# A change to a kernel

A Trainium2 kernel in raw Bass. Each change is traced through the code before it is run; then its result is given, and at the end why.

## The inputs

From the reference program:

~~~python
kernel_name = 'mk_gnn_preln_d4_gnn_r32_cd4fd2'
~~~

The reference program's inputs, by name, type and shape:

~~~text
x: float32 [3125, 64]
src: int32 [53125]
dst: int32 [53125]
edge_attr_64: float32 [53125, 64]
edge_weight: float32 [53125]
L1_gnn_W: float32 [64, 64]
L1_gnn_b: float32 [64]
L2_gnn_W_self: float32 [64, 64]
L2_gnn_W_neigh: float32 [64, 64]
L3_gnn_msg_W1: float32 [192, 128]
L3_gnn_msg_b1: float32 [128]
L3_gnn_msg_W2: float32 [128, 64]
L3_gnn_msg_b2: float32 [64]
L3_gnn_node_W1: float32 [128, 128]
L3_gnn_node_b1: float32 [128]
L3_gnn_node_W2: float32 [128, 64]
L3_gnn_node_b2: float32 [64]
L3_gnn_ln_scale: float32 [64]
L3_gnn_ln_offset: float32 [64]
~~~

## The kernel

This version passes the check below. Parts that the changes do not touch are left out, as marked.

~~~python
from contextlib import ExitStack
import concourse.bass as bass
from concourse import mybir
F32 = mybir.dt.float32
F16 = mybir.dt.float16
BF16 = mybir.dt.bfloat16
I32 = mybir.dt.int32
ALU = mybir.AluOpType
ACT = mybir.ActivationFunctionType
AX = mybir.AxisListType
N = 3125
E = 53125
D = 64
HID = 128
P = 128
NC = -(-N // P)
NPAD = NC * P
LASTN = N - (NC - 1) * P
T = -(-E // P)
FULL = E // P
TAIL = E - FULL * P
G = 4
Q = 4
IT = T // (G * Q)
ROUNDS = -(-NC // 4)
LAST_GROUP = T // G - 1
LAST_EDGES = E - LAST_GROUP * G * P
EPS = 1e-5
W = 128
assert T == G * Q * IT
WIDE = -(-N // 16) * 16
LAST_ROWS = WIDE - (NC - 1) * P
PAIRS = T // 2
PW = 20
PC = NC * PW
PS = 8
ITB = PAIRS // PS
AW = N - 1 + PW
KC = 20
SUB, KS = 32, 6
SUBS = P // SUB
KD = SUBS * KS
TK = T + KC
LOW = 2048.0
NOWHERE = 4000
NO_KEY = 512
GW = 42
RP = 3 * GW
SPAN = 4 * P
HIGH = -(-N // SPAN)
MADE = (1, 3)
SCALE = 1024.0
GROUPS = T // G
EARLY = 3 * 4 * P + 12
HALVES = (slice(0, 12), slice(12, NC))
PIECES = (slice(0, 7), slice(7, 13), slice(13, 19), slice(19, NC))
BANKS = tuple(slice(4 * k, min(4 * k + 4, NC)) for k in range(ROUNDS))
THR = SUBS * NC
FILLS = 10
IT1 = 12
NB = (T - IT1 * Q * G) // (2 * PS)
T1 = IT1 * Q * G
SC = PS * PW
SS = 16
KEYS = 3224
# ... lines 66 to 68 left out
GP = 125
PASS_DEG, PASS_L0, PASS_L1, PASS_L2, PASS_L3 = 0, 1, 4, 5, 6
NPASS = 7
def general_path(nc, sem, base_row, x, src, dst, edge_attr, edge_weight, w1, b1, w2s, w2n, mw1, mb1, mw2, mb2,
                 nw1, nb1, nw2, nb2, ln_scale, ln_offset, out):
    with ExitStack() as ctx:
        def sb(name, shape, dt=F32):
            return ctx.enter_context(nc.sbuf_tensor(name, shape, dt))
        table = nc.dram_tensor("general_table", [N, D], F32, kind="Internal").ap()
        pr_table = nc.dram_tensor("general_pr_table", [N + W, HID], F32, kind="Internal").ap()
        drel_flat = nc.dram_tensor("general_drel_flat", [T * P], F32, kind="Internal").ap()
# ... lines 80 to 130 left out
        X = sb("general_X", [P, Q, G, 2 * D])
# ... lines 132 to 140 left out
        big = ctx.enter_context(nc.psum_tensor("general_big", [P, 4, 512], F32))
        seg = ctx.enter_context(nc.psum_tensor("general_seg", [P, 4, 512], F32))
# ... lines 143 to 241 left out
            def powers(k):
                pool.wait_ge(rstd_in, k)
                pool.tensor_tensor(st_b[:, :], st_a[:, :], neg_half[0:GP, :], ALU.pow).then_inc(rstd_out, 1)
            def gathers(g):
                pool.wait_ge(table_stored, 16 * (g + 1))
                with pool.Fori(0, IT) as it:
                    for q in range(Q):
                        pool.wait_ge(idx_ready[q], g * IT + it + 1)
                        pool.wait_ge(seg_done[q], 1 + (g + 1) * IT + it)
                        pool.sem_inc(gathers_begun, 1)
                        for j in range(G):
                            pool.indirect_dma_start(
                                out=X[:, q, j, 0:D], out_offset=None, in_=table,
                                in_offset=bass.IndirectOffsetOnAxis(ap=idx[:, q, j:j + 1], axis=0)).then_inc(gathered[q], 16)
# ... lines 256 to 268 left out
        def evacuate_h(act, layer):
            for k in range(ROUNDS):
                chunks = min(4, NC - 4 * k)
                act.wait_ge(ev(f"h_ps_{layer}"), k + 1)
                nc.scalar.copy(h_t[:, 4 * k:4 * k + chunks, :],
                               seg[0:D, k % 4, 0:chunks * GP].rearrange("d (c p) -> d c p", p=GP)).then_inc(ev(f"h_t_{layer}"), 1)
# ... lines 275 to 277 left out
            def copy_idx(n, g, it, q):
                act.wait_ge(seg_done[q], 1 + n)
                nc.scalar.copy(idx[:, q, :], src_i[:, bass.ds(it * (Q * G) + q * G, G)]).then_inc(idx_ready[q], 1)
# ... lines 281 to 334 left out
            def edge_pass(n0, lhs, more=None):
                with pe.Fori(0, IT) as it:
                    for q in range(Q):
                        more(it, q)
                        pe.wait_ge(onehot_ready[q], n0 + it + 1)
                        pe.wait_ge(acc_step, n0 * (Q * G) + it * (Q * G) + (q + 1) * G)
                        for j in range(G):
                            a = lhs(q, j)
                            op = nc.tensor.matmul(seg[0:a.shape[1], q, j * W:(j + 1) * W], a, onehot[:, q, j, :],
                                                  start=True, stop=True)
                        op.then_inc(seg_done[q], 1)
            def wait_rows(g):
                def f(it, q):
                    pe.wait_ge(gathered[q], 16 * G * (g * IT + it + 1))
                return f
            def wait_ow(it, q):
                pe.wait_ge(ev(f"ow_ready{q}"), it + 1)
            def turn_acc(name):
                pe.wait_ge(acc_step, Q * G + turn_acc.passes * T)
                for c in range(NC):
                    op = nc.tensor.transpose(big_nodes[:, c, :], acc_t[:, c:N:NC], ident[0:D, 0:D])
                op.then_inc(ev(name), 1)
            def turn_h(layer):
                pe.wait_ge(ev(f"h_{layer}"), 1)
                for k in range(ROUNDS):
                    if k >= 4:
                        pe.wait_ge(ev(f"h_t_{layer}"), k - 3)
                    for c in range(4 * k, min(4 * k + 4, NC)):
                        op = nc.tensor.transpose(seg[0:D, k % 4, (c % 4) * GP:(c % 4 + 1) * GP], hs[:, c, :], ident[0:GP, 0:GP])
                    op.then_inc(ev(f"h_ps_{layer}"), 1)
# ... lines 365 to 480 left out
        def on_vector(dve):
# ... lines 482 to 484 left out
            def link(op):
                links[0] += 1
                op.then_inc(dve_chain, 1)
                dve.wait_ge(dve_chain, links[0])
            def per_node(v):
                return v[:, :].rearrange("p (c a) -> p c a", a=1).broadcast_to([GP, NC, D])
            def per_feature(v):
                return v[0:GP, :].rearrange("p (a d) -> p a d", a=1).broadcast_to([GP, NC, D])
            def invsqrt():
                pows[0] += 1
                dve.wait_ge(rstd_out, pows[0])
            def normalize(dst_, src_):
                link(dve.tensor_reduce(st_a[:, :], src_, AX.X, ALU.add))
                link(dve.tensor_scalar(st_c[:, :], st_a[:, :], 1.0 / D, None, ALU.mult))
                link(dve.tensor_tensor(dst_, src_, per_node(st_c), ALU.subtract))
                link(dve.tensor_tensor(tmp[:, :, :], dst_, dst_, ALU.mult))
                link(dve.tensor_reduce(st_c[:, :], tmp[:, :, :], AX.X, ALU.add))
                dve.tensor_scalar(st_a[:, :], st_c[:, :], 1.0 / D, EPS, ALU.mult, ALU.add).then_inc(rstd_in, 1)
                invsqrt()
                link(dve.tensor_tensor(dst_, dst_, per_node(st_b), ALU.mult))
            def pre_ln():
                normalize(hs[:, :, :], xs[:, :, :])
                link(dve.tensor_scalar(hs[:, :, :], hs[:, :, :], 0.0, None, ALU.max))
            def clear_acc():
                link(dve.memset(acc_t[:, :], 0.0))
            def edge_pass(n, weighted=False, acc=acc_t, rows=D, l3=False):
                with dve.Fori(0, IT) as it:
# ... lines 512 to 525 left out
                    for q in range(Q):
                        base = it * (Q * G) + q * G
                        bank = q % 2 if l3 else q
                        _, nodes = nc.values_load_multi_w_load_instructions(
                            base_row[0:1, bass.ds(base, G)], engines=[dve.engine], min_val=0, max_val=N - 1,
                            skip_runtime_bounds_check_because="dst holds node numbers")
                        dve.wait_ge(seg_done[q], 1 + n * IT + it + 1)
                        for j in range(G):
                            dve.wait_ge(acc_step, Q * G + n * T + base + j)
                            window = acc[:, bass.ds(nodes[j], W)]
                            dve.tensor_tensor(window, window, seg[0:rows, bank, j * W:(j + 1) * W], ALU.add).then_inc(acc_step, 1)
            dve.wait_ge(ld_edges, 9 * 16)
            dve.tensor_copy(src_t[:, :, :], raw_src[:, :, :]).then_inc(ev("src_t_ready"), 1)
# ... lines 539 to 628 left out
def dense_path(nc, sem, base_row, pair_row, x, src, dst, edge_attr, edge_weight, w1, b1, w2s, w2n, mw1, mb1, mw2, mb2,
               nw1, nb1, nw2, nb2, ln_scale, ln_offset, out):
    with ExitStack() as ctx:
        def sb(name, shape, dt=F32):
            return ctx.enter_context(nc.sbuf_tensor(name, shape, dt))
        table = nc.dram_tensor("table", [NPAD, D], F32, kind="Internal").ap()
        pr_table = nc.dram_tensor("pr_table", [NPAD, 3 * HID], BF16, kind="Internal").ap()
        table_nodes = table.rearrange("(c p) d -> p c d", p=P)
        drel_flat = nc.dram_tensor("drel_flat", [T * P], F32, kind="Internal").ap()
        A = sb("A", [P, NC, AW], F16)
        a_words = A[:, :, :].rearrange("p s d -> p (s d)").bitcast(F32)
        carved = {"prep": 0, "l3": 0}
        def carve(phase, n):
            at = carved[phase]
            carved[phase] = at + n
            assert at + n <= NC * AW // 2
            return a_words[:, at:at + n]
# ... lines 646 to 661 left out
        row_of = sb("row_of", [P, 1])
        iota_8 = sb("iota_8", [P, P, 8], F16)
        iota_r = sb("iota_r", [P, PC], F16)
        chunk_start = sb("chunk_start", [P, NC])
# ... lines 666 to 720 left out
        X = carve("l3", Q * G * 2 * D).rearrange("p (q j d) -> p q j d", q=Q, j=G)
# ... lines 722 to 756 left out
        spill = nc.dram_tensor("spilled_adjacency", [P, NC - SS, AW], F16, kind="Internal").ap()
        place = [0]
        def carve1(n):
            at = place[0]
            place[0] = at + n
            assert at + n <= (NC - SS) * AW // 2
            return spilled_words[:, at:at + n]
# ... lines 764 to 771 left out
        big = ctx.enter_context(nc.psum_tensor("big", [P, 4, 512], F32))
        seg = ctx.enter_context(nc.psum_tensor("seg", [P, 4, 512], F32))
# ... lines 774 to 780 left out
        window_built, window_kept = sem("window_built"), sem("window_kept")
# ... lines 782 to 804 left out
        def round_nodes(n, k):
            return big[:, (n * ROUNDS + k) % 4, :].rearrange("p (c k d) -> p c k d", k=2, d=D)
# ... lines 807 to 809 left out
        def pr_round(k):
            chunks = min(4, NC - 4 * k)
            return big[:, k % 4, 0:chunks * HID].rearrange("p (c h) -> p c h", h=HID)
        def per_node(v):
            return v[:, :].rearrange("p (c a) -> p c a", a=1).broadcast_to([P, NC, D])
        def load_nodes(eng, row, at, n, top):
            _, v = nc.values_load_multi_w_load_instructions(
                row[0:1, bass.ds(at, n)], engines=[eng.engine], min_val=0, max_val=top,
                skip_runtime_bounds_check_because="node or tile numbers, bounded where they were made")
            return v
        def load_rows(eng, raw, flat):
            raw = raw.rearrange("p (c e) -> p c e", e=P)
            eng.dma_start(raw[:, 0:3, :], flat[0:3 * P * P].rearrange("(c p e) -> p c e", p=P, e=P)).then_inc(ld_edges, 16)
            eng.dma_start(raw[0:FULL - 3 * P, 3, :], flat[3 * P * P:FULL * P].rearrange("(p e) -> p e", e=P)).then_inc(ld_edges, 16)
            eng.dma_start(raw[FULL - 3 * P:T - 3 * P, 3, 0:TAIL], flat[FULL * P:E].rearrange("(p e) -> p e", p=1)).then_inc(ld_edges, 16)
# ... lines 825 to 839 left out
        def early_done(eng):
            eng.wait_ge(ld_edges, 13 * 16)
            eng.wait_ge(bases_loaded, 8 * 16)
            eng.wait_ge(ld_x, 32)
            eng.wait_ge(ld_w, 16 * 4)
            eng.wait_ge(fills, FILLS)
# ... lines 846 to 891 left out
            def load_keys(made_before, tile, u):
                sp.wait_ge(senders_ready, made_before + 1)
                sp.dma_start(keys[:, u, :], src[bass.ds(tile * P, P)].partition_broadcast(P)).then_inc(keys_loaded[u], 16)
# ... lines 895 to 923 left out
        def pad_edges(pool):
# ... lines 925 to 935 left out
            for tile, pattern, per_partition in (
                    (starts, [[SUB, THR]], 0), (iota_p[:, :], [[1, 1]], 1), (iota_8[:, :, :], [[1, P], [0, 8]], 0),
                    (iota_43[:, :], [[1, 1]], 43), (iota_r[:, :], [[1, PC]], 0), (chunk_start[:, :], [[P, NC]], 0)):
                pool.iota(tile, pattern, base=0, channel_multiplier=per_partition,
# ... lines 940 to 944 left out
            def pool_link(op):
                pool_links[0] += 1
                op.then_inc(pool_chain, 1)
                pool.wait_ge(pool_chain, pool_links[0])
# ... lines 949 to 961 left out
            def rows_summed(it, q):
                pool.wait_ge(seg_done[q], 1 + it)
            def rows_transposed(it, q):
                pool.wait_ge(transposed[q % 2], 1 + 2 * it + q // 2)
# ... lines 966 to 986 left out
            pool.sem_inc(ev("w_parts_ready"), 1)
# ... lines 988 to 990 left out
            def chunk_distance(c):
                firsts = load_nodes(pool, first_row, c * SUBS, SUBS, T)
                pool.wait_ge(hot_d_ready, c)
                for u in range(SUBS):
                    pool.tensor_tensor(rel[:, u * KS:(u + 1) * KS], dst_c[:, bass.ds(firsts[u], KS)],
                                       chunk_start[:, bass.ds(c, 1)].broadcast_to([P, KS]), ALU.subtract).then_inc(ev("rel_ready"), 1)
                pool.wait_ge(hot_d_used, c)
                for u in range(SUBS):
                    pool.tensor_copy(w_near[:, u * KS:(u + 1) * KS, :], w_parts[:, bass.ds(firsts[u], KS), :]).then_inc(ev("w_near_ready"), 1)
# ... lines 1000 to 1007 left out
            def one_step(it, s, first, last):
                for lag, f in stages:
                    if first <= s - lag < last:
                        f(it + (s - lag) // Q, (s - lag) % Q)
            for s in range(peeled * Q):
                one_step(0, s, 0, GROUPS)
            with eng.Fori(peeled, IT) as it:
                for s in range(Q):
                    one_step(it, s, -longest, Q)
            for s in range(longest):
                one_step(IT, s, -longest, 0)
        def copy_idx(it, q):
            nc.scalar.copy(idx[:, q, :], src_i[:, bass.ds(it * (Q * G) + q * G, G)]).then_inc(idx_ready[q], 1)
        def on_scalar(act):
            for free in x_t_ready + hid_ready + msg_ready:
                act.sem_inc(free, 1)
            act.sem_inc(window_kept, 4)
            act.wait_ge(ld_edges, 13 * 16)
            nc.scalar.copy(dst_t, raw_dst).then_inc(ev("dst_t_ready"), 1)
            act.wait_ge(ev("src_lo_ready"), 1)
            nc.scalar.copy(key_l_t, src_lo).then_inc(ev("key_l_t_ready"), 1)
            nc.scalar.copy(src_t, raw_src).then_inc(ev("src_t_ready"), 1)
            for n, b, t in ((5, 4, drel[:, :]), (6, 6, wcol[:, :])):
                act.wait_ge(ev("cols_ps"), n)
                nc.scalar.copy(t, banks[b][:, 0:TK]).then_inc(ev("edge_cols"), 1)
            act.wait_ge(ev("w2_ps"), 1)
            nc.scalar.copy(w2_t[:, :], banks[7][:, 0:D]).then_inc(ev("edge_cols"), 1)
            act.wait_ge(ev("centred0"), 1)
            nc.scalar.activation(cur[:, :, :], total, ACT.Square).then_inc(ev("squares0"), 1)
            act.wait_ge(ev("edges_cleared"), 1)
            def keep_windows(it, degrees):
                bases = load_nodes(act, pair_row, it * PS, PS, N - 1)
                for k in range(PS):
                    act.wait_ge(window_built, it * PS + (PS + 1 + k))
                    act.wait_ge(window_kept, it * PS + (k + 4))
                    nc.scalar.copy(A[:, :, bass.ds(bases[k], PW)],
                                   big[:, k % 4, 0:PC].rearrange("p (s d) -> p s d", d=PW)).then_inc(window_kept, 1)
                    if degrees and k == PS - 2:
                        act.wait_ge(hot_d_used, it)
                        nc.scalar.copy(deg[:, bass.ds(it - 1, 1), :], seg[:, 0:1, 0:4]).then_inc(ev("deg_kept"), 1)
            keep_windows(0, False)
            with act.Fori(1, ITB) as it:
                keep_windows(it, True)
            act.wait_ge(ev("w_parts_ready"), 1)
            nc.scalar.copy(src_i[:, :], banks[5][:, 0:TK]).then_inc(ev("src_kept"), 1)
            def copy_sums(n):
                for k in range(ROUNDS):
                    cols = min(4 * P, WIDE - 4 * k * P)
                    act.wait_ge(ev("sums_ps"), n * ROUNDS + k + 1)
                    if n * ROUNDS + k >= 2:
                        act.wait_ge(ev("sums_nodes"), n * ROUNDS + k - 1)
                    nc.scalar.activation(sums_t[:, k % 2, 0:cols], seg[:, 2 + k % 2, 0:cols], ACT.Copy,
                                         scale=part_scale[:, 0:1]).then_inc(ev("sums_t"), 1)
            for n in range(3):
                copy_sums(n)
            act.wait_ge(ev("src_kept"), 1)
            for q in range(Q):
                copy_idx(0, q)
            for k in range(ROUNDS):
                n = min(4, NC - 4 * k) * P
                act.wait_ge(ev("conv1_ps"), k + 1)
                nc.scalar.copy(acc_t[:, 4 * k * P:4 * k * P + n], seg[0:D, k % 2, 0:n]).then_inc(ev("conv1_t"), 1)
            def next_idx1(it, q):
                act.wait_ge(seg_done[q], 1 + it)
                copy_idx(it, q)
            def keep_block(b, buf, more):
                if not (isinstance(b, int) and b < 2):
                    act.wait_ge(ev("applied"), b - 1)
                for k in range(PS):
                    act.wait_ge(window_built, b * PS + (ITB * PS + PS + 1 + k))
                    nc.scalar.copy(stage1[:, buf, :, k * PW:(k + 1) * PW],
                                   big[:, k % 4, 0:PC].rearrange("p (s d) -> p s d", d=PW)).then_inc(window_kept, 1)
                    if k % 2:
                        more(b, k // 2)
            def idx_behind(b, q):
                if q:
                    if not (isinstance(b, int) and (b < 2 or b - 1 >= IT1)):
                        next_idx1(b - 1, q - 1)
                elif not (isinstance(b, int) and b < 3):
                    next_idx1(b - 2, Q - 1)
            for b in range(4):
                keep_block(b, b % 2, idx_behind)
            with act.Fori(2, NB // 2 - 1) as bb:
                for u in range(2):
                    keep_block(bb * 2 + u, u, idx_behind)
            for b in range(NB - 2, NB):
                keep_block(b, b % 2, idx_behind)
            for q in range(Q):
                act.wait_ge(seg_done[q], 1 + IT1)
                copy_idx(0, q)
            copy_sums(3)
            for k in range(ROUNDS):
                n = min(4, NC - 4 * k) * P
                act.wait_ge(ev("h_ps_L2"), k + 1)
                if k >= 2:
                    act.wait_ge(ev("turn2_used"), k - 1)
                nc.scalar.copy(turn2_ring[:, k % 2, 0:n], seg[:, k % 2, 0:n]).then_inc(ev("h_t_L2"), 1)
            for k in range(ROUNDS):
                n = min(4, NC - 4 * k) * P
                act.wait_ge(ev("h_ps_L3"), k + 1)
                nc.scalar.copy(h_t[:, 4 * k * P:4 * k * P + n], seg[D:2 * D, k % 4, 0:n]).then_inc(ev("h_t_L3"), 1)
            def pr_cols(k):
                return slice(4 * k, min(4 * k + 4, NC))
            for k in range(ROUNDS + 1):
                if k < ROUNDS:
                    act.wait_ge(ev("pr_ps"), k + 1)
                    nc.scalar.copy(pr_parts[:, pr_cols(k), 0, :], pr_round(k)).then_inc(ev("pr_high"), 1)
                if k:
                    act.wait_ge(ev("pr_copied"), k)
                    nc.scalar.copy(pr_parts[:, pr_cols(k - 1), 1, :], pr_rest[:, pr_cols(k - 1), :]).then_inc(ev("pr_middle"), 1)
            act.wait_ge(ld_l3, 15 * 16)
            def next_idx(it, q):
                if isinstance(it, int) and it == 0:
                    return
                act.wait_ge(transposed[q % 2], 1 + 2 * it + q // 2)
                copy_idx(it, q)
            def copy_rows(it, q):
                r, k = q % 2, it * 2 + q // 2
                act.wait_ge(transposed[r], k + 3)
                act.wait_ge(hid_done[r], k + 2)
                nc.scalar.copy(x_t[:, r, :], big[:, r, :]).then_inc(x_t_ready[r], 1)
            def hidden(it, q):
                r, k = q % 2, it * 2 + q // 2
                act.wait_ge(hid_done[r], k + 3)
                act.wait_ge(msg_done[r], k + 1)
                nc.scalar.activation(hid_t[:, r, :], big[:, 2 + r, :], ACT.Relu, bias=mb1_sb).then_inc(hid_ready[r], 1)
            def message(it, q):
                r, k = q % 2, it * 2 + q // 2
                act.wait_ge(msg_done[r], k + 2)
                if q >= 2:
                    act.wait_ge(seg_done[q - 2], 2 + IT1 + it)
                else:
                    act.wait_ge(seg_done[q + 2], 1 + IT1 + it)
                nc.scalar.activation(msg[:, r, :, :], seg[:, 2 + r, 0:G * D].rearrange("p (j d) -> p j d", d=D),
                                     ACT.Relu).then_inc(msg_ready[r], 1)
            steps(act, [(0, next_idx), (3, copy_rows), (4, hidden), (5, message)])
            for k in range(ROUNDS):
                n = min(4, NC - 4 * k) * P
                act.wait_ge(ev("y1_ps"), k + 1)
                if k >= 2:
                    act.wait_ge(ev("y1_used"), k - 1)
                nc.scalar.activation(y1_t[:, k % 2, 0:n], seg[:, k % 4, 0:n], ACT.Relu, bias=nb1_sb).then_inc(ev("y1_ready"), 1)
        def on_tensor(pe):
            for free in seg_done + hid_done + msg_done:
                pe.sem_inc(free, 1)
            for free in hid_done:
                pe.sem_inc(free, 1)
            pe.sem_inc(rows_made, 2)
            pe.sem_inc(window_built, PS)
            for free in transposed:
                pe.sem_inc(free, 2)
            pe.wait_ge(fills, FILLS)
            def turn_rows0(b, t, name):
                pe.wait_ge(ev(name + "_ready"), 1)
                for c in range(4):
                    op = nc.tensor.transpose(banks[b][:, c * P:(c + 1) * P], t[:, c * P:(c + 1) * P], ident[:, :])
                op.then_inc(ev("cols_ps"), 1)
            turn_rows0(0, dst_t, "dst_t")
            turn_rows0(1, key_r_t, "key_r_t")
            turn_rows0(2, key_l_t, "key_l_t")
            turn_rows0(3, key_b_t, "key_b_t")
            pe.wait_ge(ev("below_ready"), 1)
            for c in range(4):
                op = nc.tensor.matmul(banks[7][0:1, P:P + THR], ones[:, :], below[:, c * THR:(c + 1) * THR], start=(c == 0), stop=(c == 3))
            op.then_inc(ev("counts_ps"), 1)
            turn_rows0(4, drel_t, "drel_t")
            for c in range(4):
                op = nc.tensor.transpose(banks[6][:, c * P:(c + 1) * P], raw_w[:, c * P:(c + 1) * P], ident[:, :])
            op.then_inc(ev("cols_ps"), 1)
            turn_rows0(5, src_t, "src_t")
            pe.wait_ge(ld_w, 16 * 4)
            pe.wait_ge(ev("ranges_ready"), 1)
            nc.tensor.transpose(banks[7][:, 0:D], w2_cat[:, :], ident[0:D, 0:D]).then_inc(ev("w2_ps"), 1)
            pe.wait_ge(ev("edge_cols"), 3)
            pe.wait_ge(ev("keys_ready"), 1)
            def windows(it, degrees):
                for k in range(PS):
                    h = k // 4
                    if k % 4 == 0:
                        pe.wait_ge(lanes_ready, it * 2 + (h + 1))
                    pe.wait_ge(hot_r_ready, it * PS + (k + 1))
                    pe.wait_ge(window_kept, it * PS + (k + 1))
                    for j in range(2):
                        nc.tensor.matmul(big[:, k % 4, 0:PC], hot_l[:, h, :, (2 * k + j) % 8], hot_r[:, 2 * (k % 4) + j, :],
                                         start=(j == 0), stop=(j == 1))
                    last = 2 * k - 1 if k else 15
                    nc.tensor.matmul(big[:, k % 4, 0:PC].rearrange("p (s d) -> p s d", d=PW)[:, :, 0], hot_l[:, last // 8, :, last % 8],
                                     hot_b[:, h, :, k % 4], start=False, stop=True, skip_group_check=True).then_inc(window_built, 1)
                    if degrees and k == PS - 3:
                        pe.wait_ge(hot_d_ready, it)
                        pe.wait_ge(ev("w_near_ready"), it * SUBS)
                        pe.wait_ge(ev("deg_kept"), it - 1)
                        for u in range(SUBS):
                            for t in range(u * KS, (u + 1) * KS):
                                op = nc.tensor.matmul(seg[u * SUB:(u + 1) * SUB, 0, 0:4], hot_d[:, :, t], w_near[:, t, :],
                                                      start=(t == u * KS), stop=(t == (u + 1) * KS - 1))
                        op.then_inc(hot_d_used, 1)
            windows(0, False)
            with pe.Fori(1, ITB) as it:
                windows(it, True)
            pe.wait_ge(window_kept, PAIRS + 4)
            def dense_sums(n):
                parts = x_parts[n % 2 if n < 3 else 0]
                pieces = PIECES if n in (0, 3) else BANKS
                earlier = [0, len(PIECES), len(PIECES) + ROUNDS, len(PIECES) + 2 * ROUNDS][n]
                def turn_round(k):
                    pe.wait_ge(ev("sums_t"), n * ROUNDS + k + 1)
                    if n * ROUNDS + k >= 4:
                        pe.wait_ge(ev("sums_read"), n * ROUNDS + k - 3)
                    for c in range(4 * k, min(4 * k + 4, NC)):
                        wide = min(P, WIDE - c * P)
                        op = nc.tensor.transpose(big[0:wide, (n * ROUNDS + k) % 4, (c % 4) * P:(c % 4 + 1) * P],
                                                 sums_t[:, k % 2, (c % 4) * P:(c % 4) * P + wide], ident[:, :])
                    op.then_inc(ev("sums_nodes"), 1)
                for k in range(ROUNDS):
                    cols = min(4 * P, WIDE - 4 * k * P)
                    if n * ROUNDS + k >= 2:
                        pe.wait_ge(ev("sums_t"), n * ROUNDS + k - 1)
                    for s in range(NC):
                        if 0 < k < ROUNDS - 1 and s == 8:
                            turn_round(k - 1)
                        if k == 0:
                            for i, piece in enumerate(pieces):
                                if s == piece.start:
                                    pe.wait_ge(ev("parts_ready"), earlier + i + 1)
                        if n == 3 and s == SS:
                            pe.wait_ge(ev(f"reloaded{k}"), 16)
                        op = nc.tensor.matmul(seg[:, 2 + k % 2, 0:cols], parts[:, s, :, :], A[:, s, 4 * k * P:4 * k * P + cols],
                                              start=(s == 0), stop=(s == NC - 1))
                    op.then_inc(ev("sums_ps"), 1)
                turn_round(ROUNDS - 2)
                turn_round(ROUNDS - 1)
            for n in range(3):
                dense_sums(n)
            pe.wait_ge(ev("conv1_in"), 1)
            pe.wait_ge(ev("src_kept"), 1)
            for k in range(ROUNDS):
                if k >= 2:
                    pe.wait_ge(ev("conv1_t"), k - 1)
                for c in range(4 * k, min(4 * k + 4, NC)):
                    op = nc.tensor.transpose(seg[0:D, k % 2, (c % 4) * P:(c % 4 + 1) * P], cur[:, c, :], ident[:, :])
                op.then_inc(ev("conv1_ps"), 1)
            pe.wait_ge(ev("conv1_t"), ROUNDS)
            def weigh_pairs(b, q):
                it = b + ITB
                for k in (2 * q, 2 * q + 1):
                    h = k // 4
                    if k % 4 == 0:
                        pe.wait_ge(lanes_ready, it * 2 + (h + 1))
                    pe.wait_ge(hot_r_ready, it * PS + (k + 1))
                    pe.wait_ge(window_kept, it * PS + (k + 1))
                    for j in range(2):
                        for m in range(2):
                            op = nc.tensor.matmul(big[:, k % 4, 0:PC], hot_l1[:, h, m, :, (2 * k + j) % 8], hot_r1[:, 2 * (k % 4) + j, :],
                                                  start=(j == 0 and m == 0), stop=(j == 1 and m == 1))
                    op.then_inc(window_built, 1)
            def apply_block(b, buf, q):
                if q == 0:
                    pe.wait_ge(window_kept, (b + ITB) * PS + (PS + 4))
                    if not (isinstance(b, int) and b == 0):
                        pe.wait_ge(acc_step, b * 12 - 11)
                for s in range(PIECES[q].start, PIECES[q].stop):
                    op = nc.tensor.matmul(seg[0:D, 2 + buf, 0:SC], cur[:, s, :], stage1[:, buf, s, :],
                                          start=(s == 0), stop=(s == NC - 1))
                if q == Q - 1:
                    op.then_inc(ev("applied"), 1)
            def group_sums(it, q):
                pe.wait_ge(gathered[q], (it + 1) * (16 * G))
                pe.wait_ge(onehot_ready[q], it + 1)
                pe.wait_ge(acc_step, it * 12 + (1 + (2, 3, 8, 13)[q]))
                for j in range(G):
                    op = nc.tensor.matmul(seg[0:D, q % 2, 0:GW], rows1[:, q, j, :], onehot1[:, q, j, :],
                                          start=(j == 0), stop=(j == G - 1))
                op.then_inc(seg_done[q], 1)
            for q in range(Q):
                weigh_pairs(0, q)
            for q in range(Q):
                weigh_pairs(1, q)
                apply_block(0, 0, q)
            with pe.Fori(1, NB // 2) as bb:
                for u in range(2):
                    for q in range(Q):
                        weigh_pairs(bb * 2 + u, q)
                        apply_block(bb * 2 + (u - 1), (u + 1) % 2, q)
                        group_sums(bb * 2 + (u - 2), q)
            for q in range(Q):
                apply_block(NB - 1, (NB - 1) % 2, q)
            pe.wait_ge(acc_step, Q + SUMS1)
            for c in range(NC):
                op = nc.tensor.matmul(big_nodes[:, c, :], acc_t[:, c * P:(c + 1) * P], w1_sb[:, :], start=True, stop=True)
                if c % 8 == 7 or c == NC - 1:
                    op.then_inc(ev("conv1_out"), 1)
            dense_sums(3)
            pe.wait_ge(ev("nb_ready"), 1)
            for k in range(ROUNDS + 1):
                if k < ROUNDS:
                    if k >= 2:
                        pe.wait_ge(ev("h_t_L2"), k - 1)
                    for c in range(4 * k, min(4 * k + 4, NC)):
                        op = nc.tensor.transpose(seg[:, k % 2, (c % 4) * P:(c % 4 + 1) * P], h_nb[:, c, :], ident[:, :])
                    op.then_inc(ev("h_ps_L2"), 1)
                if k >= 1:
                    pe.wait_ge(ev("h_t_L2"), k)
                    for c in range(4 * k - 4, min(4 * k, NC)):
                        op = nc.tensor.matmul(big_nodes[:, c, :], turn2_ring[:, (k - 1) % 2, (c % 4) * P:(c % 4 + 1) * P], w2_t[:, :],
                                              start=True, stop=True)
                    op.then_inc(ev("turn2_used"), 1)
            pe.wait_ge(ev("h_L3"), 1)
            for k in range(ROUNDS):
                if k >= 4:
                    pe.wait_ge(ev("h_t_L3"), k - 3)
                for c in range(4 * k, min(4 * k + 4, NC)):
                    op = nc.tensor.transpose(seg[:, k % 4, (c % 4) * P:(c % 4 + 1) * P], h_nb[:, c, :], ident[:, :])
                op.then_inc(ev("h_ps_L3"), 1)
            pe.wait_ge(ev("mw1_r_loaded"), 16)
            for k in range(ROUNDS):
                pe.wait_ge(ev("h_t_L3"), k + 1)
                if k >= 4:
                    pe.wait_ge(ev("pr_copied"), k - 3)
                for c in range(4 * k, min(4 * k + 4, NC)):
                    op = nc.tensor.matmul(big[:, k % 4, (c % 4) * HID:(c % 4 + 1) * HID], h_t[:, c * P:(c + 1) * P], mw1_r, start=True, stop=True)
                op.then_inc(ev("pr_ps"), 1)
            pe.wait_ge(ev("pr_copied"), ROUNDS)
            pe.wait_ge(ld_l3, 15 * 16)
            pe.wait_ge(ev("mb2_ready"), 1)
            def make_rows(it, q):
                if q not in MADE:
                    return
                u = q // 2
                pe.wait_ge(senders_ready, it * 2 + (u + 3))
                pe.wait_ge(rows_chosen, it * 2 + (u + 1))
                nc.tensor.matmul(made, hot_high[:, u, :], others, start=True, stop=False)
                for m in (1, 2, 3, 0):
                    held = h_parts[:, :, m::4, :]
                    for k in range(2):
                        op = nc.tensor.matmul(made[:, 0:held.shape[2] * D], hot_low[:, u, m, :], held[:, k, :, :],
                                              start=False, stop=(m == 0 and k == 1))
                op.then_inc(rows_made, 1)
            def turn_rows(it, q):
                r, k = q % 2, it * 2 + q // 2
                if q in MADE:
                    pe.wait_ge(gathered[q], it * (16 * G - 16) + (16 * G * IT1 + 16 * G - 16))
                    pe.wait_ge(rows_chosen, it * 2 + (q // 2 + 2))
                else:
                    pe.wait_ge(gathered[q], (it + (IT1 + 1)) * (16 * G))
                pe.wait_ge(edges_loaded[q], (it + 1) * 16)
                pe.wait_ge(x_t_ready[r], k + 1)
                for j in range(G):
                    op = nc.tensor.transpose(big[:, r, j * P:(j + 1) * P], X[:, q, j, :], ident[:, :])
                op.then_inc(transposed[r], 1)
            def hidden_sums(it, q):
                r, k = q % 2, it * 2 + q // 2
                pe.wait_ge(x_t_ready[r], k + 2)
                pe.wait_ge(hid_ready[r], k + 1)
                pe.wait_ge(onehot_t_ready[q], it + 1)
                pe.wait_ge(prw_loaded[q], (it + 1) * 16)
                nc.tensor.matmul(big[:, 2 + r, :], mw1_se, x_t[:, r, :], start=True, stop=False)
                nc.tensor.matmul(big[:, 2 + r, :], prw[:, q, :], onehot_t[:, q, :], start=False, stop=True).then_inc(hid_done[r], 1)
            def message_sums(it, q):
                r, k = q % 2, it * 2 + q // 2
                pe.wait_ge(hid_ready[r], k + 2)
                pe.wait_ge(msg_ready[r], k + 1)
                nc.tensor.matmul(seg[:, 2 + r, 0:G * D], ones_bf[:, :], mb2_sum, start=True, stop=True)
                for j in range(G):
                    op = nc.tensor.matmul(seg[:, 2 + r, j * D:(j + 1) * D], hid_t[:, r, j * P:(j + 1) * P],
                                          mw2_sb, start=False, stop=True, skip_group_check=True)
                op.then_inc(msg_done[r], 1)
            def window_sums(it, q):
                r, k = q % 2, it * 2 + q // 2
                pe.wait_ge(msg_ready[r], k + 2)
                pe.wait_ge(onehot_ready[q], it + (IT1 + 1))
                pe.wait_ge(acc_step, it * Q + (Q + SUMS1 + q - 1))
                for j in range(G):
                    op = nc.tensor.matmul(seg[r * D:(r + 1) * D, 0, 0:GW], msg[:, r, j, :], onehot3[:, q, j, :],
                                          start=(j == 0), stop=(j == G - 1))
                op.then_inc(seg_done[q], 1)
            pe.wait_ge(ev("h_parts_ready"), 1)
            steps(pe, [(0, make_rows), (1, turn_rows), (2, hidden_sums), (3, message_sums), (4, window_sums)])
            pe.wait_ge(acc_step, Q + SUMS1 + GROUPS)
            for k in range(ROUNDS + 1):
                if k < ROUNDS:
                    n = min(4, NC - 4 * k) * P
                    cols = slice(4 * k * P, 4 * k * P + n)
                    if k >= 4:
                        pe.wait_ge(ev("y1_ready"), k - 3)
                    nc.tensor.matmul(seg[:, k % 4, 0:n], nw1_ah, acc_mem[:, cols], start=True, stop=True).then_inc(ev("y1_ps"), 1)
                if k >= 1:
                    pe.wait_ge(ev("y1_ready"), k)
                    for c in range(4 * k - 4, min(4 * k, NC)):
                        op = nc.tensor.matmul(big_nodes[:, c, :], y1_t[:, (k - 1) % 2, (c % 4) * P:(c % 4 + 1) * P], nw2_sb,
                                              start=True, stop=True)
                    op.then_inc(ev("y1_used"), 1)
        def on_vector(dve):
            dve.sem_inc(acc_step, Q)
            dve.sem_inc(senders_ready, 2)
            dve.sem_inc(rows_chosen, 1)
            links = [0]
            def link(op):
                links[0] += 1
                op.then_inc(dve_chain, 1)
                dve.wait_ge(dve_chain, links[0])
            def per_feature(v):
                return v.rearrange("p (a d) -> p a d", a=1).broadcast_to([P, NC, D])
            def invsqrt(root=st_b[:, :], square=st_a[:, :], step=st_d[:, :]):
                guess = root.bitcast(I32)
                link(dve.tensor_scalar(guess, square.bitcast(I32), 1, None, ALU.logical_shift_right))
                link(dve.tensor_scalar(guess, guess, -1.0, float(0x5f3759df), ALU.mult, ALU.add))
                for _ in range(3):
                    link(dve.tensor_tensor(step, root, root, ALU.mult))
                    link(dve.scalar_tensor_tensor(step, step, -0.5, square, ALU.mult, ALU.mult))
                    link(dve.scalar_tensor_tensor(root, step, 1.5, root, ALU.add, ALU.mult))
            bank_cols = [slice(8 * m, min(8 * m + 8, NC)) for m in range(4)]
            def centre(dst_, src_, tmp, cols):
                link(dve.tensor_reduce(st_a[:, cols], src_[:, cols, :], AX.X, ALU.add))
                link(dve.tensor_scalar(st_c[:, cols], st_a[:, cols], 1.0 / D, None, ALU.mult))
                link(dve.tensor_tensor(dst_[:, cols, :], src_[:, cols, :], per_node(st_c)[:, cols, :], ALU.subtract))
                link(dve.tensor_tensor(tmp[:, cols, :], dst_[:, cols, :], dst_[:, cols, :], ALU.mult))
                link(dve.tensor_reduce(st_c[:, cols], tmp[:, cols, :], AX.X, ALU.add))
                link(dve.tensor_scalar(st_a[:, cols], st_c[:, cols], 1.0 / D, EPS, ALU.mult, ALU.add))
            def split3(value, parts, rest):
                link(dve.tensor_copy(parts(0), value))
                link(dve.tensor_tensor(rest, value, parts(0), ALU.subtract))
                link(dve.tensor_copy(parts(1), rest))
                link(dve.tensor_tensor(rest, rest, parts(1), ALU.subtract))
                link(dve.tensor_copy(parts(2), rest))
            def one_hots(n, onehot, weighted, it, q):
                dve.wait_ge(seg_done[q], it + (1 + n * IT1))
                for j in range(G):
                    t = it * (Q * G) + (q * G + j)
                    if weighted:
                        op = dve.tensor_scalar(onehot[:, q, j, :], iota_r[:, 0:GW], drel[:, bass.ds(t, 1)], wcol[:, bass.ds(t, 1)],
                                               ALU.is_equal, ALU.mult)
                    else:
                        op = dve.tensor_scalar(onehot[:, q, j, :], iota_r[:, 0:GW], drel[:, bass.ds(t, 1)], None, ALU.is_equal)
                op.then_inc(onehot_ready[q], 1)
            def add_window(n, sums, it, q, steps_done):
                node = load_nodes(dve, base_row, it * (Q * G) + q * G, 1, N - 1)[0]
                dve.wait_ge(seg_done[q], it + (2 + n * IT1))
                dve.wait_ge(acc_step, steps_done)
                window = acc_t[:, bass.ds(node, GW)]
                dve.tensor_tensor(window, window, sums, ALU.add).then_inc(acc_step, 1)
            def weighted_lanes(b, h):
                it = b + ITB
                tiles = bass.ds(b * (2 * PS) + (T1 + 8 * h), 8)
                dve.wait_ge(window_built, it * PS + (5 + 4 * h))
                same_as(lanes1, key_l[:, tiles], P, 8).then_inc(ev("lanes_plain"), 1)
                dve.wait_ge(ev("lanes_plain"), b * 2 + (h + 1))
                for m, part in enumerate((mantissa_hi, mantissa_lo)):
                    op = dve.tensor_tensor(hot_l1[:, h, m, :, :], lanes1,
                                           part[:, tiles].rearrange("p (a k) -> p a k", a=1).broadcast_to([P, P, 8]), ALU.mult)
                op.then_inc(lanes_ready, 1)
            def weighted_hots(b, q):
                it = b + ITB
                for k in (2 * q, 2 * q + 1):
                    dve.wait_ge(window_built, it * PS + (k + 5))
                    for j in range(2):
                        t = b * (2 * PS) + (T1 + 2 * k + j)
                        op = dve.tensor_scalar(hot_r1[:, 2 * (k % 4) + j, :], iota_r[:, :], key_r[:, bass.ds(t, 1)],
                                               scale1[:, bass.ds(t, 1)], ALU.is_equal, ALU.mult)
                    op.then_inc(hot_r_ready, 1)
            def add_pairs(b, buf, half, steps_done):
                nodes = load_nodes(dve, pair_row, b * PS + (T1 // 2 + 4 * half), 4, N - 1)
                dve.wait_ge(ev("applied"), b + 1)
                for i in range(4):
                    k = 4 * half + i
                    dve.wait_ge(acc_step, steps_done + i)
                    window = acc_t[:, bass.ds(nodes[i], PW)]
                    dve.tensor_tensor(window, window, seg[0:D, 2 + buf, k * PW:(k + 1) * PW], ALU.add).then_inc(acc_step, 1)
            def block_step(b, buf, hots, rows, sums, added):
                for q in range(Q):
                    if hots and q % 2 == 0:
                        weighted_lanes(b, q // 2)
                    if hots:
                        weighted_hots(b, q)
                    if rows:
                        one_hots(0, onehot1, True, b - 2, q)
                    at = b * 12 - 23 + (0, 1, 2, 7)[q]
                    if sums(q):
                        group = (b - 2, q - 3) if q == 3 else (b - 3, q + 1)
                        add_window(0, seg[0:D, group[1] % 2, 0:GW], group[0], group[1], at)
                    if added and q >= 2:
                        add_pairs(b - 2, buf, q - 2, at + (1 if hots or q == 2 else 0))
            def senders(it, q):
                if q % 2:
                    return
                u = q // 2
                dve.wait_ge(keys_loaded[u], (it + 1) * 16)
                dve.tensor_scalar(keys_low[:, u, :], keys[:, u, :], SPAN - 1, None, ALU.bitwise_and).then_inc(ev("keys_split"), 1)
                dve.tensor_scalar(keys_high[0:HIGH, u, :], keys[0:HIGH, u, :], 9, None, ALU.logical_shift_right).then_inc(ev("keys_split"), 1)
                dve.wait_ge(ev("keys_split"), it * 4 + (2 * u + 2))
                dve.wait_ge(rows_made, it * 2 + (u + 1))
                for m in range(4):
                    dve.tensor_scalar(hot_low[:, u, m, :], keys_low[:, u, :], iota_4[:, m:m + 1], 1.0 / SCALE, ALU.is_equal, ALU.mult)
                dve.tensor_scalar(hot_high[:, u, :], keys_high[0:HIGH, u, :], iota_p[0:HIGH, 0:1], None, ALU.is_equal).then_inc(senders_ready, 1)
            def choose_rows(it, q):
                if q not in MADE:
                    return
                u = q // 2
                dve.wait_ge(rows_made, it * 2 + (u + 3))
                dve.wait_ge(transposed[q % 2], 1 + 2 * it + q // 2)
                dve.tensor_reduce(X[:, q, 2, 0:D], made.rearrange("p (s f) -> p f s", f=D), AX.X, ALU.max).then_inc(rows_chosen, 1)
            def receivers(it, q):
                dve.wait_ge(hid_done[q % 2], 1 + 2 * it + q // 2)
                dve.wait_ge(drel_loaded[q], (it + 1) * 16)
                dve.tensor_scalar(onehot_t[:, q, :], drel_bc[:, q, :], row_of[0:RP, 0:1], None, ALU.is_equal).then_inc(onehot_t_ready[q], 1)
            dve.wait_ge(ld_edges, 13 * 16)
            dve.wait_ge(bases_loaded, 8 * 16)
            dve.wait_ge(fills, FILLS)
            def rows_of(v):
                return v.rearrange("p (c e) -> p c e", e=P)
            def per_tile(v):
                return v.rearrange("p (c a) -> p c a", a=1).broadcast_to([P, 4, P])
# ... lines 1520 to 1543 left out
            def same_as(out_, keys, lanes, wide):
                return dve.tensor_tensor(out_, keys.rearrange("p (a k) -> p a k", a=1).broadcast_to([P, lanes, wide]),
                                         iota_8[:, 0:lanes, 0:wide], ALU.is_equal)
            def window_hots(it, degrees):
                for h in range(2):
# ... lines 1549 to 1571 left out
            def split_features(buf, value, rest, cols):
                parts = x_parts[buf]
                link(dve.tensor_copy(parts[:, cols, 0, :], value))
                link(dve.tensor_tensor(rest, value, parts[:, cols, 0, :], ALU.subtract))
                link(dve.tensor_scalar(parts[:, cols, 1, :], rest, LOW, None, ALU.mult))
# ... lines 1577 to 1603 left out
            def both_parts(out_, n, k, rows, wide):
                nodes = round_nodes(n, k)[rows, 0:wide, :, :]
                link(dve.tensor_reduce(out_, nodes.rearrange("p c k d -> p c d k"), AX.X, ALU.add))
# ... lines 1607 to 1729 left out
SHARED = {"ow_ready0": "pr_high", "ow_ready1": "pr_middle", "ow_ready2": "keys_loaded0", "ow_ready3": "keys_loaded1",
          "rstd_in": "senders_ready", "rstd_out": "rows_made", "self_out": "rows_chosen", "self_kept": "keys_split",
          "neigh_out": "h_parts_ready"}
def build(nc, *args):
    dst = args[2]
    with ExitStack() as ctx:
        sems = {}
        def sem(name):
            if name not in sems:
                sems[name] = ctx.enter_context(nc.semaphore(name))
            return sems[name]
        base_row = ctx.enter_context(nc.sbuf_tensor("base_row", [1, T + G], I32))
        pair_row = ctx.enter_context(nc.sbuf_tensor("pair_row", [1, PAIRS], I32))
        crowded = ctx.enter_context(nc.sbuf_tensor("crowded", [1, 1], I32))
        base_loaded, base_steps, crowded_ready = sem("base_loaded"), sem("base_steps"), sem("crowded_ready")
        with nc.sbuf_tensor("early_loads", [P, EARLY], F32), \
                nc.sbuf_tensor("tile_block", [1, T], I32) as tile_block, nc.sbuf_tensor("same", [1, 4, T], F32) as same:
# ... lines 1747 to 1750 left out
        def is_crowded(eng):
            eng.wait_ge(crowded_ready, 1)
            _, v = nc.values_load_multi_w_load_instructions(
                crowded[0:1, 0:1], engines=[eng.engine], min_val=0, max_val=1,
                skip_runtime_bounds_check_because="a comparison's result")
            return v[0] != 0
        @block.sync
        def _(sp):
            sp.dma_start(base_row[:, 0:FULL], dst[0:FULL * P].rearrange("(a t e) -> a t e", a=1, e=P)[:, :, 0],
                         allow_slow_non_contiguous=True).then_inc(base_loaded, 16)
            sp.dma_start(base_row[:, FULL:T], dst[FULL * P:FULL * P + 1].rearrange("(a t) -> a t", a=1)).then_inc(base_loaded, 16)
            dense["load_edges"](sp)
            with sp.If(is_crowded(sp)):
                dense["early_done"](sp)
                general["sync"](sp)
            with sp.Else():
                dense["sync"](sp)
        @block.gpsimd
        def _(pool):
            dense["pad_edges"](pool)
            with pool.If(is_crowded(pool)):
                dense["early_done"](pool)
                general["gpsimd"](pool)
            with pool.Else():
                dense["gpsimd"](pool)
        @block.scalar
        def _(act):
            dense["load_bases"](act)
            with act.If(is_crowded(act)):
                dense["early_done"](act)
                general["scalar"](act)
            with act.Else():
                dense["scalar"](act)
        @block.tensor
        def _(pe):
            with pe.If(is_crowded(pe)):
                dense["early_done"](pe)
                general["tensor"](pe)
            with pe.Else():
                dense["tensor"](pe)
# ... lines 1791 to 1813 left out
_INS = ['x', 'src', 'dst', 'edge_attr_64', 'edge_weight', 'L1_gnn_W', 'L1_gnn_b', 'L2_gnn_W_self', 'L2_gnn_W_neigh',
        'L3_gnn_msg_W1', 'L3_gnn_msg_b1', 'L3_gnn_msg_W2', 'L3_gnn_msg_b2', 'L3_gnn_node_W1', 'L3_gnn_node_b1',
        'L3_gnn_node_W2', 'L3_gnn_node_b2', 'L3_gnn_ln_scale', 'L3_gnn_ln_offset']
_OUTS = [((N, D), 'float32')]
def kernel(**inputs):
# ... lines 1819 to 1824 left out
    for name in _INS:
        a = _np.ascontiguousarray(inputs[name])
        arrays[f"in_{name}_dram"] = a
        args.append(nc.dram_tensor(f"in_{name}_dram", a.shape, _mybir.dt.from_np(a.dtype), kind="ExternalInput").ap())
    for i, (shape, dtype) in enumerate(_OUTS):
        dt = _mybir.dt.from_np(_np.dtype(dtype))
        args.append(nc.dram_tensor(f"out_{i}_dram", shape, dt, kind="ExternalOutput").ap())
# ... lines 1832 to 1836 left out
~~~

## The check

Each version is built for the chip and then run in the instruction-level simulator with its race detector on. The run must end, and the outputs must be finite and agree with the reference within bounds. A version can fail by a data race, a semaphore race, a deadlock, NaN or inf, wrong values, a read of memory that it has not written, or a refusal by the build. The simulator fills memory that was never written with NaN and refuses most reads of bytes that still belong to an earlier tile.

## Change 1, to the kernel above

~~~diff
--- before.py
+++ after.py
@@ -1206,6 +1206,10 @@
             with pe.Fori(1, ITB) as it:
                 windows(it, True)
             pe.wait_ge(window_kept, PAIRS + 4)
+            def keep_warm(bank, products):
+                for _ in range(products):
+                    nc.tensor.matmul(bank, iota_8[:, 0:P // 8, :], iota_8[:, 0:4 * P // 8, :], start=True, stop=True)
+            keep_warm(seg[:, 1, :], 26)
             def dense_sums(n):
                 parts = x_parts[n % 2 if n < 3 else 0]
                 pieces = PIECES if n in (0, 3) else BANKS
@@ -1239,6 +1243,7 @@
                 turn_round(ROUNDS - 1)
             for n in range(3):
                 dense_sums(n)
+            keep_warm(seg[:, 1, :], 46)
             pe.wait_ge(ev("conv1_in"), 1)
             pe.wait_ge(ev("src_kept"), 1)
             for k in range(ROUNDS):
@@ -1292,11 +1297,13 @@
                         group_sums(bb * 2 + (u - 2), q)
             for q in range(Q):
                 apply_block(NB - 1, (NB - 1) % 2, q)
+            keep_warm(big[:, 3, :], 8)
             pe.wait_ge(acc_step, Q + SUMS1)
             for c in range(NC):
                 op = nc.tensor.matmul(big_nodes[:, c, :], acc_t[:, c * P:(c + 1) * P], w1_sb[:, :], start=True, stop=True)
                 if c % 8 == 7 or c == NC - 1:
                     op.then_inc(ev("conv1_out"), 1)
+            keep_warm(seg[:, 1, :], 60)
             dense_sums(3)
             pe.wait_ge(ev("nb_ready"), 1)
             for k in range(ROUNDS + 1):
@@ -1312,6 +1319,7 @@
                         op = nc.tensor.matmul(big_nodes[:, c, :], turn2_ring[:, (k - 1) % 2, (c % 4) * P:(c % 4 + 1) * P], w2_t[:, :],
                                               start=True, stop=True)
                     op.then_inc(ev("turn2_used"), 1)
+            keep_warm(seg[:, 2, :], 48)
             pe.wait_ge(ev("h_L3"), 1)
             for k in range(ROUNDS):
                 if k >= 4:
~~~

### Trace

1. Hunks in order.
   - Hunk 1 adds `keep_warm(bank, products)`, a run of matmuls from `iota_8` with `start=True, stop=True`. It calls it on `seg[:, 1, :]` 26 times, after `pe.wait_ge(window_kept, PAIRS + 4)` and before `dense_sums(0)`.
   - Hunk 2 calls it on `seg[:, 1, :]` 46 times after `dense_sums(2)`, before the waits on `conv1_in` and `src_kept`.
   - Hunk 3 calls it on `big[:, 3, :]` 8 times after the last `apply_block`, and on `seg[:, 1, :]` 60 times after the conv1 products.
   - Hunk 4 calls it on `seg[:, 2, :]` 48 times before the `h_L3` wait.
   - No semaphore, tag or allocation changes.

2. Operands. `iota_8` is `[P, P, 8]` F16 in SBUF. `iota_8[:, 0:16, :]` is 128 stationary columns and `iota_8[:, 0:64, :]` is 512 moving columns. The output is 128 by 512 fp32, one 2 KiB bank, which the Trainium skill's PSUM page allows. `iota_8` is written by `pool.iota`; PE has passed `pe.wait_ge(fills, FILLS)`. The lines that raise `fills` are partly left out, but the windows consume hots made from `iota_8` by then. The operands raise no objection.

3. Hunk 1: does anybody still need bank 1 of `seg`? Sizes first: T = 416, PAIRS = 208, ITB = 26, NC = 25, ROUNDS = 7, NB = 14, TK = 436. Early on PE runs `turn_rows0(5, src_t, "src_t")`, transposing 512 columns into `banks[5]`. The only printed reader is `nc.scalar.copy(src_i[:, :], banks[5][:, 0:TK]).then_inc(ev("src_kept"), 1)`.

4. Which physical bank is `banks[5]`? Its definition is left out, so eliminate. `big` and `seg` take 4 banks each, all 8.
   - ScalarE reads `banks[5]` only after every `keep_windows`, while `windows` writes columns 0:500 of `big[:, k % 4]`. So it is none of the four `big` banks.
   - `windows` writes degrees to `seg[..., 0, 0:4]` from trip 1, so it is not `seg` 0.
   - `dense_sums(0)` writes `seg[:, 2 + k % 2, ...]` before any wait on `src_kept`, so it is not `seg` 2 or 3.
   - What remains is `seg` 1. It agrees with PE waiting `src_kept` just before the conv1 transposes into `seg[0:D, k % 2, ...]`.

5. Is the copy done when PE reaches the new products? ScalarE gives `window_kept` 4 at the start. `keep_windows(0, False)` adds 8, and the loop over 1..25 adds 200. The total is 212 = PAIRS + 4, so PE passes as soon as the last window copy (trip 25, k = 7) completes. ScalarE's next lines are `act.wait_ge(ev("w_parts_ready"), 1)` and then the `src_i` copy. That copy is later than the increment releasing PE. PE has waited on nothing raised by or after it: `edge_cols` 3 covers drel, wcol and w2 only.

6. Could some other wait on PE order the two? Between `window_kept` and the first `keep_warm` matmul there is only the `def`. The `src_kept` wait stands after `dense_sums(2)`, far below. In the old order nothing on PE touched `seg` 1 between the `window_kept` wait and that wait. Now 26 writes to all 128 partitions of the bank run unordered with the ScalarE read of columns 0:436. The PSUM page says a TensorE write and a ScalarE read on one bank and quadrant at once is a `PSUM_COLLISION`. If the writes come first, `src_i` receives iota products (up to 128 * 15 * 63 = 120960) instead of node numbers, and `copy_idx` passes them to gathers.

7. Hunk 2: the same bank. By now PE has waited on `sums_t`, raised by ScalarE copies behind the `src_i` copy in its strict FIFO queue. That call comes after the read; the first call is not helped.

8. Hunk 3: `big` 3 was read by `keep_block`. `apply_block(13, ...)` at q = 0 waits `window_kept` for (13 + 26) * 8 + 12 = 324 = 4 + 208 + 112, so all copies are done. Then `seg` 1: its `group_sums` readers are the `add_window` steps, covered by `pe.wait_ge(acc_step, Q + SUMS1)`; `SUMS1` is defined out of sight.

9. Hunk 4: `seg` 2 was last read by `copy_sums(3)` at k = 6; the final `turn_round(6)` waited `sums_t` 28. The turn2 section uses `seg` 0 and 1. The next `seg` 2 writer is on PE itself, in order. Closed.

10. Weighing: the first call of `keep_warm` is certain to be unordered with the `src_i` copy, on any schedule. Garbage indices or wrong values would be a consequence met later. The forecast is that the race detector reports the PE write to `seg` bank 1 against the ScalarE read of `banks[5]`.

Verdict before the run: it fails with a data race (chance of passing: 4 in 100).

### Result

The version failed with a data race.

~~~text
PsumBankConflict: PSUM bank conflict (core 0): PE WRITE(seg) and the earlier Activation READ(seg) both use PSUM bank 5, partitions 0-31, and nothing orders them: the earlier instruction is Activation instruction #253 and engine PE is only synchronized with Activation instructions through #252.
Prior Instruction I-2145 : ACT TensorCopy wait:S[w_parts_ready]>=1 out=[dt.int32@src_i_set:[[436, 128], [1, 436]]] in=[dt.float32@seg_set+512:[[2048, 128], [1, 436]]]  update:S[src_kept]++1
Current Instruction I-3879 :  PE Matmult wait:S[window_kept]>=212 out=[dt.float32@seg_set+512:[[2048, 128], [1, 512]]] in=[dt.float16@iota_8_set:[[1024, 128], [1, 512]], dt.float16@iota_8_set:[[1024, 128], [1, 128]]] start_tensor_calc=True stop_tensor_calc=True tile_size=(128, 128) tile_position=(0, 0) 
~~~

## Trying a fix

Steps 4 to 6 found this: I-3879 is the first `keep_warm` product, released at `window_kept` 212 through Activation #252, and I-2145 is #253, the `src_i` copy out of PSUM bank 5. The warming needs a bank whose readers 212 already covers.

~~~diff
--- before.py
+++ after.py
@@ -1210,5 +1210,5 @@
                 for _ in range(products):
                     nc.tensor.matmul(bank, iota_8[:, 0:P // 8, :], iota_8[:, 0:4 * P // 8, :], start=True, stop=True)
-            keep_warm(seg[:, 1, :], 26)
+            keep_warm(big[:, 3, :], 26)
             def dense_sums(n):
                 parts = x_parts[n % 2 if n < 3 else 0]
~~~

All 212 counts of `window_kept` are needed, so the final ScalarE read of `big` 3 is complete, and `turn_round(3)` rewrites that bank later in PE order. No wait or count changes. The second call follows `sums_t` 21, behind the `src_i` copy; the others follow their printed readers. The remaining risk is a left-out reader of `big` 3 or `seg` 1, or a fault hidden by the first, which seems small. Chance of passing: 88 in 100.

The patched version passed the check.

The pass confirms that the products in `big` bank 3, released at `window_kept` 212, are ordered after its readers; the patched version was not run on a chip. The patch cures the fault: it adds no wait and keeps all 26 products, which may still run beside the `src_i` copy because they now use another bank. The other four calls passed along with it, none tested alone. No other printed place needs mending. Left-out readers of the banks were only weighed as a risk.

## Why change 1 failed

The deciding rule comes from the message and the Trainium skill's PSUM page: two engines on one bank and quadrant must be ordered. Before the change, PE's next writes to this bank, the conv1 transposes, stood behind `pe.wait_ge(ev("src_kept"), 1)`. A chip would be exposed too (not run): overlap raises `PSUM_COLLISION` and mostly spoils the read, and products landing first would replace the indices.

The trace in hindsight. The forecast was right. Steps 4 and 5 decided it, and both hold. The definition of `banks` is left out, so step 4 was an inference; the message's `seg_set+512` settles it. Recounted: T 416, NB 14, `window_kept` 212 and 324, `sums_t` 28, product bound 120960. Step 8 relied on the unprinted `SUMS1`, and step 2 on unprinted raises of `fills`. The patched version keeps the four later calls as the change wrote them: `seg` bank 1 with 46 products, `big` bank 3 with 8, `seg` bank 1 with 60 and `seg` bank 2 with 48. Its pass supports steps 7 to 9 in the simulator.

To carry over. When filler matmuls are added to a PSUM bank, list the other engines' earlier accesses to the bank under every alias. Check that some wait the filler's engine has already passed covers each access, for example by counting the access itself or a later compute instruction behind it in the same in-order queue. A wait that counts only the instruction ahead of the access does not cover it.
